# A change to a kernel

A Trainium2 kernel in raw Bass for eight cores. Each change is traced through the code before it is run; then its result is given, and at the end why.

## The inputs

From the reference program:

~~~python
kernel_name = 'mk_seq_postln_d1_jaxref_r8_e93d8a'
~~~

The reference program's inputs, by name, type and shape, before any split over the cores:

~~~text
L0_attn_x: float32 [2, 2048, 128]
L0_attn_W_in: float32 [128, 512]
L0_attn_conv_w: float32 [256, 1, 4]
L0_attn_conv_b: float32 [256]
L0_attn_W_x: float32 [256, 33]
L0_attn_A_log: float32 [256, 16]
L0_attn_D_param: float32 [256]
L0_attn_dt_bias: float32 [256]
L0_attn_W_out: float32 [256, 128]
L0_ffn_w_gate: float32 [352, 128]
L0_ffn_w_up: float32 [352, 128]
L0_ffn_w_down: float32 [128, 352]
~~~

## The kernel

This version passes the check below. Parts that the changes do not touch are left out, as marked.

~~~python
from contextlib import ExitStack
import concourse.bass as bass
from concourse import mybir
F32 = mybir.dt.float32
BF16 = mybir.dt.bfloat16
ALU = mybir.AluOpType
ACT = mybir.ActivationFunctionType
AX_X = mybir.AxisListType.X
P = 128
DM = 128
NH = 2
DI = NH * P
NS = 16
NTAP = 4
HALO = NTAP - 1
FI = 352
FJ = -(-FI // P)
FP = FJ * P
QB = 16
WCOLS = 2 * FP + FI
EPS = 1e-5
LOGIT_MAX = 40.0
MAGIC = float(2 ** 22)
LEAST = 1.5 * MAGIC
SHRINK = 1.0 - 2.0 ** -22
N_CORES = 8
T = 512
N_PRE_T = 3 * T
LEN = (T, 2 * T, T)
N_PRE = len(LEN) - 1
SEG = N_PRE
OFF = tuple(sum(LEN[:c]) for c in range(N_PRE + 1))
PIECES = tuple(n // T for n in LEN)
ALL_T = sum(LEN)
TT = T // P
GROUPS = tuple((t, t + 1) for t in range(TT))
Q_FIRST = tuple(lo * FI // QB for lo, _ in GROUPS)
VEC_STATES = ((12, 14), (0, 3, 6, 9, 12))
AT_CONV = (0, 13)
AT_Z = (1, 1)
AT_R = (4, 2)
AT_LESS = (8, 5)
AT_LESS2 = (10, 7)
AT_SILU = (5, 2)
AT_DT = (9, 5)
AT_MID = (10, 7)
AT_THIRD = (11, 9)
AT_CLAMP = (6, 3)
AT_SOFTPLUS = (10, 6)
AT_LAG = 11
AT_U = (11, 10)
AT_ZERO = 11
AT_TURN = 13
AT_KEEP = 1
FFN_ORDER = (0, 1, 2, 0, 0, 3, 1, 1, 2, 2, 0, 0, 3, 0, 0, 3, 1, 1, 0, 1, 0, 1, 0, 2, 3, 2, 1, 2,
             1, 2, 1, 3, 3, 2, 3, 2, 2, 0, 3, 0, 3, 0, 3, 0, 1, 0, 1, 1, 1, 2, 1, 2, 0, 2, 3, 0,
             3, 0, 3, 2, 1, 2, 1, 3, 1, 3, 2, 2, 3, 2, 3, 3, 0, 1, 0, 1, 2, 2, 3, 3, 3)
N_WEIGHT = 8
N_WIDE = N_WEIGHT // 2
N_BROW = 4
N_BWIDE = 2
N_CROW = 3
N_PROD = 3
N_H = 3
V_PROD = ((NS - 2, 1), (NS - 1, 0), (NS - 1, 1))
N_SPLIT = 3
ROWS = N_SPLIT * 2 * NS
LOOK = 2
LAG = 2
C_LATE = 1
WARM_UP = 9
WARM_HEAD = 20
WARM_X = (16, 0, 0, 0)
WARM_H = (4, 2, 2, 0)
QSTEPS = 8
Q_ABS = 5
PACK = {}
# ... lines 78 to 80 left out
PACK_COLS = sum(w for _, w in PACK.values())
def is_vec(c, s):
    return s in VEC_STATES[c]
def drives(c, s, half=NH - 1):
    done = sum(t < s + (half == NH - 1) for t in VEC_STATES[c]) * PIECES[c]
    return sum(len(VEC_STATES[b]) * PIECES[b] for b in range(c)) + done + (half < NH - 1)
def weighed(c, s, half=NH - 1):
    done = sum(t not in VEC_STATES[c] for t in range(s + (half == NH - 1))) * PIECES[c]
    return sum((NS - len(VEC_STATES[b])) * PIECES[b] for b in range(c)) + done + (half < NH - 1)
def sums(c, s, half=NH - 1):
    return NH * (c * NS + s) + half + 1
def last_vec(c, s):
    return max(((b, t) for b in range(N_PRE) for t in VEC_STATES[b] if (b, t) < (c, s)), default=None)
def mamba_ffn_program(nc, x_pre, x_seg, x_rows, pack, taps, w_in_d, w_out_d, w_ffn, out):
    ctx = ExitStack()
    with ctx:
        def sb(name, shape, dt=F32):
            return ctx.enter_context(nc.sbuf_tensor(name, shape, dt))
        def bank(name):
            return ctx.enter_context(nc.psum_tensor(name, [P, T], F32))
        def sem(name):
            return ctx.enter_context(nc.semaphore(name))
        packed = sb("packed", [P, PACK_COLS])
        def param(name, *shape):
            at, width = PACK[name]
            t = packed[:, at:at + width]
            return t.rearrange("p (h n) -> p h n", h=NH) if shape else t
        conv_bias, dt_b, d_skip, valid, ident, pick = (param(n) for n in ("conv_b", "dt_bias", "D", "valid", "eye", "pick"))
        a_log, w_x = param("A_log", NH), param("W_x", NH)
        w_in = sb("w_in", [P, 2 * DI])
        taps_bc = sb("taps_bc", [P, DI, NTAP])
        w_conv = sb("w_conv", [P, NTAP, DI])
        w_valid = sb("w_valid", [P, N_PRE_T // T, NH, 2 * NS])
# ... lines 114 to 123 left out
        seg_t = sb("seg_t", [P, HALO + T])
        xc = sb("xc", [P, NH, ALL_T])
        silu_z = sb("silu_z", [P, NH, T])
        pick_row = sb("pick_row", [ROWS, 2 * NS], BF16)
        neg_eye = sb("neg_eye", [(N_SPLIT - 1) * 2 * NS, 2 * NS], BF16)
        bc_rest = sb("bc_rest", [4 * NS, T])
        bc_parts = sb("bc_parts", [ROWS, ALL_T], BF16)
# ... lines 131 to 134 left out
        acc = sb("acc", [P, N_PRE, NH, NS])
# ... lines 136 to 156 left out
        def tokens(c, piece=None):
            if piece is None:
                return slice(OFF[c], OFF[c] + LEN[c])
            return slice(OFF[c] + piece * T, OFF[c] + (piece + 1) * T)
        def h_at(s, halves):
            return lag[:, halves, s % N_H * T:(s % N_H + 1) * T]
        def prod_at(s, halves):
            return dt[:, halves, s % N_PROD * T:(s % N_PROD + 1) * T]
        def c_row_at(s):
            return xc[:, 0, s % N_CROW * T:(s % N_CROW + 1) * T]
        def weight_at(c, s, half):
            if PIECES[c] == 2:
                return weight[:, s % N_WIDE * 2 + half]
            return weight[:, s % N_WEIGHT, half * T:(half + 1) * T]
        kd_banks = ctx.enter_context(nc.psum_tensor("kd_banks", [P, 4, T], F32))
        row_banks = ctx.enter_context(nc.psum_tensor("row_banks", [P, 4, T], F32))
        def wide(banks, first):
            return banks[:, first:first + 2].rearrange("p b t -> p (b t)")
        d_banks = kd_banks[:, 2:4]
        d_bank = [kd_banks[:, 2 + half] for half in range(NH)]
        b_bank = [row_banks[:, i] for i in range(N_BROW)]
        k_bank = [kd_banks[:, i] for i in range(2)]
        conv_bank = [k_bank, [wide(kd_banks, 0), wide(kd_banks, 2)], k_bank]
        r_bank = [k_bank[0], wide(kd_banks, 0), k_bank[0]]
        bc_bank = [k_bank[1], wide(kd_banks, 2), k_bank[1]]
        zero_bank = [b_bank[3], wide(kd_banks, 0)]
        def piece_of(bank, piece):
            return bank[:, piece * T:(piece + 1) * T]
        def row_bank(c, s):
            return wide(row_banks, s % N_BWIDE * 2) if PIECES[c] == 2 else b_bank[s % N_BROW]
        seg_b_bank, seg_c_bank = b_bank[0:2], b_bank[2:4]
        y_bank = k_bank
        tile_first, tile_second = (*d_bank, *b_bank[2:4]), (*b_bank[0:2], *k_bank)
        first_banks, second_banks = ([banks[lo:hi] for lo, hi in GROUPS] for banks in (tile_first, tile_second))
        def tile_at(banks, g, first=0):
            n = GROUPS[g][1] - GROUPS[g][0]
            return banks[:, first * n * P:(first + 1) * n * P]
# ... lines 194 to 216 left out
        xc_ready = sem("xc_ready")
        z_done = sem("z_done")
        z_ready = sem("z_ready")
        r_done = sem("r_done")
        bc_done = sem("bc_done")
        pick_ready = sem("pick_ready")
        neg_ready = sem("neg_ready")
        w_valid_ready = sem("w_valid_ready")
        bc_part = sem("bc_part")
        bc_high = sem("bc_high")
        bc_mid = sem("bc_mid")
        bc_ready = sem("bc_ready")
# ... lines 229 to 232 left out
        lag_ready = sem("lag_ready")
        u_ready = sem("u_ready")
        b_rep = sem("b_rep")
        drive_done = sem("drive_done")
        w_ready = sem("w_ready")
        z_weighted = sem("z_weighted")
        acc_done = sem("acc_done")
# ... lines 240 to 271 left out
        def _(sp):
            first = T + HALO
            for half in range(NH):
                at = slice(half * P, (half + 1) * P)
                sp.dma_start(w_in[:, at], w_in_d[:, at]).then_inc(conv_loaded[half], 16)
                sp.dma_start(taps_bc[:, at, :], taps[:, at, :].broadcast_to([P, P, NTAP])).then_inc(conv_loaded[half], 16)
                if half == 0:
                    sp.dma_start(pre_t[:, 0:first], x_pre[:, 0:first]).then_inc(first_loaded, 16)
                    sp.dma_start(packed[:, :], pack).then_inc(loaded, 16)
            sp.dma_start(w_raw[:, :], w_ffn).then_inc(ffn_loaded, 16)
            sp.dma_start(w_out[:, :, :], w_out_d).then_inc(ffn_loaded, 16)
            sp.dma_start(pre_t[:, first:], x_pre[:, first:]).then_inc(x_loaded, 16)
            sp.dma_start(seg_t[:, :], x_seg).then_inc(x_loaded, 16)
            sp.dma_start(w_in[:, DI:], w_in_d[:, DI:]).then_inc(x_loaded, 16)
            sp.dma_start(x_res[:, :, :], x_rows.rearrange("(t p) d -> p t d", p=P)).then_inc(res_loaded, 16)
            for (lo, hi), last_norm in zip(GROUPS, normed[1]):
                sp.wait_ge(last_norm, hi - lo)
                sp.dma_start(out[lo * P:hi * P, :].rearrange("(t p) d -> p t d", p=P),
                             out_rows[:, lo:hi]).then_inc(stored, 16)
            sp.wait_ge(stored, 16 * len(GROUPS))
        @block.tensor
        def _(pe):
            mm, turn = nc.tensor.matmul, nc.tensor.transpose
            def conv(c, half, piece, taps_from):
                if piece == 0 and taps_from == 0:
                    if c == 0:
                        pe.wait_ge(wc_ready, half + 1)
                    if c == 1 and half == 0:
                        pe.wait_ge(dt_ready, NH)
                        pe.wait_ge(bc_ready, 1)
                    if c == 1 and half == 1:
                        pe.wait_ge(x_loaded, 48)
                        pe.wait_ge(wc_ready, NH)
                    if c == SEG:
                        pe.wait_ge(lag_ready, N_PRE * NH)
                for tap in range(taps_from, taps_from + 2):
                    if c == SEG:
                        moving = seg_t[:, tap:tap + T]
                    else:
                        first = OFF[c] + piece * T + HALO - tap
                        moving = pre_t[:, first:first + T]
                    last = mm(piece_of(conv_bank[c][half], piece), w_conv[:, tap, half * P:(half + 1) * P], moving,
                              start=tap == 0, stop=tap == NTAP - 1)
                if taps_from + 2 == NTAP and piece + 1 == PIECES[c]:
                    last.then_inc(conv_done[half], 1)
            def z(half):
                pe.wait_ge(xc_ready, SEG * NH + half + 1)
                mm(k_bank[half][:, :], w_in[:, DI + half * P:DI + (half + 1) * P], seg_t[:, HALO:HALO + T],
                   start=True, stop=True).then_inc(z_done, 1)
            def r(c):
                if c == 0:
                    pe.wait_ge(loaded, 16)
                pe.wait_ge(xc_ready, (c + 1) * NH)
                if c == SEG:
                    pe.wait_ge(z_ready, 1)
                for piece in range(PIECES[c]):
                    for half in range(NH):
                        last = mm(piece_of(r_bank[c], piece), w_x[:, half, 2 * NS:2 * NS + 1].broadcast_to([P, P]),
                                  xc[:, half, tokens(c, piece)], start=half == 0, stop=half == NH - 1)
                last.then_inc(r_done, 1)
            def bc(c, parts):
                if c == SEG:
                    pe.wait_ge(z_ready, 2)
                if c == 0:
                    pe.wait_ge(w_valid_ready, 1)
                if c == 1 and parts == 1:
                    pe.wait_ge(neg_ready, 1)
                if parts > 0:
                    pe.wait_ge(bc_part, (c - 1) * (N_SPLIT - 1) + parts + 1)
                taken = slice((parts - 1) * 2 * NS, parts * 2 * NS)
                for piece in range(PIECES[c]):
                    to = piece_of(bc_bank[c], piece)[0:2 * NS]
                    if parts == 0:
                        for half in range(NH):
                            by = w_x[:, half, 0:2 * NS] if c == SEG else w_valid[:, OFF[c] // T + piece, half]
                            last = mm(to, by, xc[:, half, tokens(c, piece)], start=half == 0, stop=half == NH - 1)
                    else:
                        last = mm(to, neg_eye[taken, :], bc_parts[taken, tokens(c, piece)], start=False, stop=True,
                                  skip_group_check=True)
                last.then_inc(bc_done, 1)
            def row_read(c, s):
                if is_vec(c, s):
                    pe.wait_ge(drive_done, drives(c, s))
                else:
                    pe.wait_ge(acc_done, sums(c, s))
            def stay_warm(bank, products):
                last = None
                for _ in range(products):
                    last = mm(bank, zeros[:, 0:P], zeros[:, 0:bank.shape[-1]], start=True, stop=True)
                return last
            def zero_r():
                pe.wait_ge(dt_ready, 2 * NH)
                for piece in range(PIECES[1]):
                    last = stay_warm(piece_of(zero_bank[1], piece), 1)
                last.then_inc(d_zeroed, 1)
            def row(c, s):
                if s == 0:
                    pe.wait_ge(bc_ready, c + 1)
                if (c, s) == (0, 0):
                    pe.wait_ge(pick_ready, 1)
                if (c, s) == (0, 3):
                    pe.wait_ge(lag_ready, NH)
                if c == 0 and s >= N_BROW:
                    row_read(0, s - N_BROW)
                if c == 1 and s < N_BWIDE:
                    row_read(0, NS - N_BROW + 2 * s)
                    row_read(0, NS - N_BROW + 2 * s + 1)
                if c == 1 and s >= N_BWIDE:
                    row_read(1, s - N_BWIDE)
                for piece in range(PIECES[c]):
                    last = mm(piece_of(row_bank(c, s), piece), pick_row[:, s:s + 1].broadcast_to([ROWS, P]),
                              bc_parts[:, tokens(c, piece)], start=True, stop=True)
                last.then_inc(b_rep, 1)
            def turn_weights(n):
                pe.wait_ge(wq, QSTEPS)
                if n == 0:
                    pe.wait_ge(dt_ready, (SEG + 1) * NH)
                if n == 1:
                    pe.wait_ge(bc_ready, SEG + 1)
                if n == 2:
                    pe.wait_ge(w_kept, 1)
                for j in range(FJ):
                    last = turn(k_bank[n % 2][:, j * P:(j + 1) * P],
                                w_quant[:, (n * FJ + j) * P:(n * FJ + j + 1) * P], ident)
                last.then_inc(w_turned, 1)
            pe.wait_ge(zeros_ready, 1)
            stay_warm(zero_bank[0], WARM_UP).then_inc(d_zeroed, 1)
            pe.wait_ge(first_loaded, 16)
            for half in range(NH):
                conv(0, half, 0, 0)
                conv(0, half, 0, 2)
            r(0)
            bc(0, 0)
            conv(1, 1, 0, 0)
            conv(1, 1, 0, 2)
            conv(1, 1, 1, 0)
            conv(1, 1, 1, 2)
            for first in range(N_BROW):
                row(0, first)
            for s in range(NS):
                if s + N_BROW < NS:
                    row(0, s + N_BROW)
                if s == AT_CONV[0]: conv(1, 0, 0, 0)
                if s == AT_CONV[0] + 1: conv(1, 0, 0, 2)
                if s == AT_CONV[0] + 2: conv(1, 0, 1, 0)
                if s == AT_CONV[0] + 3: conv(1, 0, 1, 2)
                if s == AT_R[0]:
                    r(1)
                    bc(1, 0)
                if s == AT_LESS[0]: bc(1, 1)
                if s == AT_LESS2[0]: bc(1, 2)
                if s == AT_ZERO: zero_r()
                if s == AT_CONV[1]: conv(SEG, 0, 0, 0)
                if s == AT_CONV[1] + 1: conv(SEG, 0, 0, 2)
                if s == AT_CONV[1] + 2: conv(SEG, 1, 0, 0)
                if s == NS - N_BROW + 1: row(1, 0)
                if s == NS - N_BROW + 3: row(1, 1)
            for s in range(NS):
                if s + N_BWIDE < NS:
                    row(1, s + N_BWIDE)
                if s == 0: conv(SEG, 1, 0, 2)
                if (1, s) == AT_Z:
                    z(0)
                    z(1)
                if s == AT_R[1]:
                    r(SEG)
                    bc(SEG, 0)
                if s == AT_LESS[1]: bc(SEG, 1)
                if s == AT_LESS2[1]: bc(SEG, 2)
                if s == AT_TURN:
                    for part in range(3):
                        turn_weights(part)
            def seg_rows(s):
                for banks, first, at, read, reads, done in ((seg_b_bank, 0, s, sdrive_ready, NH, sb_rep),
                                                            (seg_c_bank, 2, NS + s, c_ready, 1, sc_rep)):
                    if s < 2:
                        row_read(N_PRE - 1, NS - N_BWIDE + first // 2)
                    else:
                        pe.wait_ge(read, (s - 1) * reads)
                    mm(banks[s % 2][:, :], pick_row[:, at:at + 1].broadcast_to([ROWS, P]), bc_parts[:, tokens(SEG)],
                       start=True, stop=True).then_inc(done, 1)
            def skip():
                pe.wait_ge(w_kept, 3)
                pe.wait_ge(skip_ready, 1)
                for half in range(NH):
                    mm(y_bank[half][:, :], skip_diag[:, half], xc[:, half, tokens(SEG)], start=True, stop=False)
# ... lines 458 to 492 left out
            def add_x1(g):
                pe.wait_ge(hid_ready[g], 1)
                mm(down_at[g], ident, x1[:, g], start=True, stop=False)
            def turn_qh(g):
                pe.wait_ge(qh[g], QSTEPS)
                for j in range(FJ):
                    last = turn(turn_h_at[g][:, j * P:(j + 1) * P], hid_q[:, g, j * P:(j + 1) * P], ident)
                last.then_inc(qh_turned[g], 1)
            def down(g):
                pe.wait_ge(qht[g], 1)
                for j in range(FJ):
                    last = mm(down_at[g], hid_qt[:, j, g * P:(g + 1) * P], down_t[:, j], start=False, stop=j == FJ - 1)
                last.then_inc(down_done[g], 1)
# ... lines 506 to 548 left out
        def _(act):
            fn = nc.scalar.activation
            def exp_tables():
                nc.scalar.preload_act_table_set("natural_log_exp_and_others")
            exp_tables()
            act.wait_ge(loaded, 16)
            fn(a_neg[:, :, :], a_log, ACT.Exp).then_inc(a_done, 1)
            act.wait_ge(a_done, 1)
            nc.scalar.mul(a_neg[:, :, :], a_neg[:, :, :], -1.0).then_inc(a_done, 1)
            def silu_x(c, half):
                act.wait_ge(conv_done[half], c + 1)
                fn(xc[:, half, tokens(c)], conv_bank[c][half], ACT.Silu, bias=conv_bias[:, half:half + 1]).then_inc(xc_ready, 1)
            def silu_of_z(half):
                act.wait_ge(z_done, half + 1)
                fn(silu_z[:, half], k_bank[half][:, :], ACT.Silu).then_inc(z_ready, 1)
            def take_bc(c, part):
                act.wait_ge(bc_done, (c - 1) * N_SPLIT + part + 2)
                nc.scalar.copy(bc_parts[part * 2 * NS:(part + 1) * 2 * NS, tokens(c)],
                               bc_bank[c][0:2 * NS]).then_inc(bc_part if part < N_SPLIT - 1 else bc_ready, 1)
            def log_exp(c):
                e = [dt[:, half, tokens(c)] for half in range(NH)]
                for half in range(NH):
                    act.wait_ge(v_ready, c * NH + half + 1)
                    fn(e[half], e[half], ACT.Exp).then_inc(sp_exp, 1)
                for half in range(NH):
                    act.wait_ge(sp_exp, c * NH + half + 1)
                    fn(e[half], e[half], ACT.Ln, bias=1.0).then_inc(sp_ln, 1)
            def weights(c, s):
                if c == 0 and s >= N_WEIGHT:
# ... lines 578 to 587 left out
            def keep_weights(n):
                act.wait_ge(w_turned, n + 1)
                to = (gate_t[:, :], up_t[:, :], down_t[:, :, :].rearrange("p j d -> p (j d)"))[n]
                nc.scalar.copy(to, k_bank[n % 2][:, 0:FP]).then_inc(w_kept, 1)
# ... lines 592 to 627 left out
            def take_c(s):
                act.wait_ge(sc_rep, s + 1)
                if s >= N_CROW:
                    act.wait_ge(prod_ready, s - N_CROW + 1)
                nc.scalar.copy(c_row_at(s), seg_c_bank[s % 2][:, :]).then_inc(c_ready, 1)
# ... lines 633 to 638 left out
            def magnitude(q, n, to):
                act.wait_ge(q, Q_ABS - 1)
                fn(to, n, ACT.Abs, scale=MAGIC).then_inc(q, 1)
            def abs_x(g):
                at = slice(Q_FIRST[g] * QB, Q_FIRST[g] * QB + DM)
                magnitude(qx[g], q_n[:, at], q_m[:, at])
            def abs_h(g):
                at = slice(Q_FIRST[g] * QB, Q_FIRST[g] * QB + FI)
                magnitude(qh[g], q_n[:, at], q_m[:, at])
            def keep_qx(g):
                act.wait_ge(qx_turned[g], 1)
                nc.scalar.copy(x1_qt[:, g * P:(g + 1) * P], turn_x_at[g]).then_inc(qxt[g], 1)
            def silu_gate(g):
                act.wait_ge(gate_done[g], 1)
                fn(gate[:, g], gate_at[g][0], ACT.Silu).then_inc(gate_ready[g], 1)
            def keep_qh(g):
                act.wait_ge(qh_turned[g], 1)
                nc.scalar.copy(hid_qt[:, :, g * P:(g + 1) * P],
                               turn_h_at[g].rearrange("p (j t) -> p j t", t=P)).then_inc(qht[g], 1)
# ... lines 658 to 694 left out
        def quantise(engine, ops, step, q, src, tiles, width, dst, first=0):
            blocks = tiles * width // QB
            n_, m_ = (t[:, first * QB:(first + blocks) * QB] for t in (q_n, q_m))
            scale, inv = (t[:, first:first + blocks] for t in (q_scale, q_inv))
            def spread(t):
                return t.unsqueeze(2).broadcast_to([P, blocks, QB])
            def by_block(t):
                return t.rearrange("p (b k) -> p b k", k=QB)
            if step > 1:
                engine.wait_ge(q, step - 1)
            if step == 1:
                ops.tensor_reduce(scale, by_block(src), AX_X, ALU.max, apply_absolute_value=True).then_inc(q, 1)
            if step == 2:
                ops.tensor_scalar(scale, scale, 1.0 / 6.0, 1e-12, ALU.mult, ALU.max).then_inc(q, 1)
            if step == 3:
                ops.reciprocal(inv, scale).then_inc(q, 1)
            if step == 4:
                ops.scalar_tensor_tensor(by_block(n_), by_block(src), SHRINK, spread(inv), ALU.mult,
                                         ALU.mult).then_inc(q, 1)
            if step == 6:
                ops.scalar_tensor_tensor(n_, m_, LEAST, n_, ALU.max, ALU.subtract).then_inc(q, 1)
            if step == 7:
                ops.scalar_tensor_tensor(n_, m_, LEAST, n_, ALU.max, ALU.subtract).then_inc(q, 1)
            if step == 8:
                ops.tensor_tensor(dst, n_.rearrange("p (t b k) -> p t b k", t=tiles, k=QB),
                                spread(scale).rearrange("p (t b) k -> p t b k", t=tiles), ALU.mult).then_inc(q, 1)
# ... lines 721 to 728 left out
        def _(vec):
            V = nc.vector
            def quantise_weights(step):
                if step == 1:
                    vec.wait_ge(ffn_loaded, 16 * n_ffn_loads)
                quantise(vec, V, step, wq, w_raw, 1, WCOLS, w_quant[:, 0:WCOLS].rearrange("p (t b k) -> p t b k", t=1, k=QB))
# ... lines 735 to 738 left out
                quantise(vec, V, step, qx[g], x1[:, lo:hi].rearrange("p t d -> p (t d)"), hi - lo, DM,
                         x1_q[:, lo:hi].rearrange("p t (b k) -> p t b k", k=QB), Q_FIRST[g])
            def clamp(c):
                vec.wait_ge(r_done, c + 1)
                for half in range(NH):
                    V.tensor_scalar(dt[:, half, tokens(c)], r_bank[c], dt_b[:, half:half + 1], LOGIT_MAX,
                                    ALU.add, ALU.min).then_inc(v_ready, 1)
            def softplus(c):
                for half in range(NH):
                    vec.wait_ge(sp_ln, c * NH + half + 1)
                    V.scalar_tensor_tensor(dt[:, half, tokens(c)], r_bank[c], dt_b[:, half:half + 1],
                                           dt[:, half, tokens(c)], ALU.add, ALU.max).then_inc(dt_ready, 1)
            def run_lag(c):
                if c == 0:
                    vec.wait_ge(lag0_ready, 1)
                vec.wait_ge(d_zeroed, c + 1)
                for half in range(NH):
                    vec.wait_ge(dt_ready, c * NH + half + 1)
                    if c > 0:
                        vec.wait_ge(lag_ready, (c - 1) * NH + half + 1)
                    V.tensor_tensor_scan(lag[:, half, 1 + OFF[c]:1 + OFF[c] + LEN[c]], zero_bank[c],
                                         dt[:, half, tokens(c)], lag[:, half, OFF[c]:OFF[c] + 1],
                                         ALU.max, ALU.add).then_inc(lag_ready, 1)
            def drive_step(c, s, half):
                if half == 0:
                    vec.wait_ge(b_rep, c * NS + s + 1)
                    vec.wait_ge(u_ready, c + 1)
                    if last_vec(c, s) is None:
                        vec.wait_ge(bc_ready, 2)
                    else:
                        vec.wait_ge(acc_done, sums(*last_vec(c, s)))
                if PIECES[c] == 1:
                    row = row_bank(c, s).unsqueeze(1).broadcast_to([P, NH, T])
                    V.tensor_tensor(d_banks, u[:, :, tokens(c)], row, ALU.mult).then_inc(drive_done, 1)
                else:
                    if half == 1:
                        vec.wait_ge(acc_done, sums(c, s, 0))
                    V.tensor_tensor(wide(kd_banks, 2), u[:, half, tokens(c)], row_bank(c, s),
                                    ALU.mult).then_inc(drive_done, 1)
            def sum_step(c, s):
                for half in range(NH):
                    if is_vec(c, s):
                        if half == 1 and PIECES[c] == 2:
                            drive_step(c, s, 1)
                        vec.wait_ge(w_ready, sums(c, s, half))
                        vec.wait_ge(drive_done, drives(c, s, half if PIECES[c] == 2 else NH - 1))
                        by = wide(kd_banks, 2) if PIECES[c] == 2 else d_bank[half]
                    else:
                        vec.wait_ge(b_rep, c * NS + s + 1)
                        vec.wait_ge(z_weighted, weighed(c, s, half if PIECES[c] == 2 else NH - 1))
                        by = row_bank(c, s)
                    w = weight_at(c, s, half)
                    V.scalar_tensor_tensor(w, w, 1.0, by, ALU.mult, ALU.mult,
                                           accum_out=acc[:, c, half, s:s + 1]).then_inc(acc_done, 1)
            def first_state():
                vec.wait_ge(acc_done, NH * NS * N_PRE)
                V.tensor_tensor(h0[:, :, :], acc[:, 0], acc[:, 1], ALU.add).then_inc(h0_step, 1)
            def seg_drive_step(s, half):
                if s == 0 and half == 0:
                    vec.wait_ge(u_ready, SEG + 1)
                    vec.wait_ge(acc_done, sums(*last_vec(SEG, 0)))
                vec.wait_ge(sb_rep, s + 1)
                if s > 0:
                    vec.wait_ge(h_ready, NH * (s - 1) + half + 1)
                V.tensor_tensor(d_bank[half], u[:, half, tokens(SEG)], seg_b_bank[s % 2],
                                ALU.mult).then_inc(sdrive_ready, 1)
            def scan_step(s, half):
                if s == 0 and half == 0:
# ... lines 807 to 813 left out
            def weigh_h(s, half):
                vec.wait_ge(c_ready, s + 1)
                vec.wait_ge(h_ready, NH * s + half + 1)
                vec.wait_ge(summed, NH * (s - N_PROD + 1))
                V.tensor_tensor(prod_at(s, half), h_at(s, half), c_row_at(s), ALU.mult).then_inc(v_prod_ready, 1)
# ... lines 819 to 825 left out
            def norm_stats(g, which):
                vec.wait_ge((out_done, down_done)[which][g], 1)
                V.bn_stats(stats[:, which, g], (out_at, down_at)[which][g]).then_inc(bn[which][g], 1)
            def norm_aggregate(g, which):
                vec.wait_ge(bn[which][g], 1)
                for t in range(*GROUPS[g]):
                    last = V.bn_aggr(mean_var[:, which, t], stats[:, which, t])
                last.then_inc(mv[which][g], 1)
            def norm_apply_last(g):
                vec.wait_ge(rstd_ready[1][g], 1)
                V.tensor_scalar(out_rows[:, g], down_at[g], mean_var[:, 1, g, 0:1], rstd[:, 1, g:g + 1],
                                ALU.subtract, ALU.mult).then_inc(normed[1][g], 1)
            def hidden(g, t):
                vec.wait_ge(up_done[t], 1)
                vec.wait_ge(gate_ready[t], 1)
                V.tensor_tensor(hid[:, t], gate[:, t], up_at[g][t - GROUPS[g][0]], ALU.mult).then_inc(hid_ready[t], 1)
# ... lines 842 to 874 left out
            rest = bc_rest[2 * NS:4 * NS, 0:LEN[0]]
            vec.wait_ge(bc_done, 1)
            V.tensor_copy(high, k_bank[1][0:2 * NS, 0:LEN[0]]).then_inc(bc_part, 1)
            vec.wait_ge(bc_part, 1)
            V.tensor_tensor(rest, k_bank[1][0:2 * NS, 0:LEN[0]], high, ALU.subtract).then_inc(bc_high, 1)
            softplus(0)
            run_lag(0)
            vec.wait_ge(bc_mid, 1)
            V.tensor_tensor(low, rest, mid, ALU.subtract).then_inc(bc_ready, 1)
            for c in range(N_PRE):
                for s in range(NS):
                    ahead = divmod(c * NS + s + 1, NS)
                    if ahead[0] < N_PRE and is_vec(*ahead):
                        drive_step(*ahead, 0)
                    sum_step(c, s)
                    n = c + 1
                    if s == AT_CLAMP[c]: clamp(n)
                    if s == AT_SOFTPLUS[c]: softplus(n)
                    if n < SEG and s == AT_LAG: run_lag(n)
            for half in range(NH):
                seg_drive_step(0, half)
            first_state()
# ... lines 897 to 909 left out
        def _(pool):
            G = nc.gpsimd
            G.memset(zeros[:, :], 0.0).then_inc(zeros_ready, 1)
            G.memset(minus_half[:, :], -0.5).then_inc(fills, 1)
            G.memset(eps[:, :], EPS).then_inc(fills, 1)
            G.memset(w_quant[:, WCOLS:], 0.0).then_inc(fills, 1)
            G.memset(hid_q[:, :, FI:], 0.0).then_inc(fills, 1)
            def dt_times_x(c):
                pool.wait_ge(dt_ready, (c + 1) * NH)
                pool.wait_ge(xc_ready, (c + 1) * NH)
                to, step, x = (t[:, :, tokens(c)] for t in (u, dt, xc))
                G.tensor_tensor(to, step, x, ALU.mult).then_inc(u_ready, 1)
            def weigh_u(c, s):
                pool.wait_ge(u_ready, c + 1)
                if PIECES[c] == 1:
                    pool.wait_ge(w_ready, sums(c, s))
                    w = weight[:, s % N_WEIGHT].rearrange("p (h t) -> p h t", h=NH)
                    G.tensor_tensor(w, w, u[:, :, tokens(c)], ALU.mult).then_inc(z_weighted, 1)
                    return
                for half in range(NH):
                    pool.wait_ge(w_ready, sums(c, s, half))
                    w = weight_at(c, s, half)
                    G.tensor_tensor(w, w, u[:, half, tokens(c)], ALU.mult).then_inc(z_weighted, 1)
            def weigh_h(s):
                pool.wait_ge(c_ready, s + 1)
                pool.wait_ge(h_ready, NH * (s + 1))
                if s >= N_PROD:
                    pool.wait_ge(summed, NH * (s - N_PROD + 1))
                halves = [half for half in range(NH) if (s, half) not in V_PROD]
                if halves:
                    at = slice(halves[0], halves[-1] + 1)
                    row = c_row_at(s).unsqueeze(1).broadcast_to([P, len(halves), T])
                    G.tensor_tensor(prod_at(s, at), h_at(s, at), row, ALU.mult).then_inc(prod_ready, 1)
            def inverse_deviation(g, which):
                lo, hi = GROUPS[g]
                pool.wait_ge(mv[which][g], 1)
                to = rstd[:, which, lo:hi]
                G.tensor_tensor(to, mean_var[:, which, lo:hi, 1], eps[:, lo:hi], ALU.add).then_inc(var[which][g], 1)
                pool.wait_ge(var[which][g], 1)
                G.tensor_tensor(to, to, minus_half[:, lo:hi], ALU.pow).then_inc(rstd_ready[which][g], 1)
                if (g, which) != (len(GROUPS) - 1, 1):
                    pool.wait_ge(rstd_ready[which][g], 1)
                    G.tensor_scalar(shift[:, which, lo:hi], mean_var[:, which, lo:hi, 0], rstd[:, which, lo:hi], -1.0,
                                    ALU.mult, ALU.mult).then_inc(shift_ready[which][g], 1)
            pool.wait_ge(fills, 4)
            dt_times_x(0)
            for c in range(N_PRE):
                for s in range(NS):
                    if not is_vec(c, s):
                        weigh_u(c, s)
                    if s == AT_U[c]: dt_times_x(c + 1)
            for s in range(NS):
                weigh_h(s)
            for g in range(len(GROUPS)):
                inverse_deviation(g, 0)
            for g in range(len(GROUPS)):
                inverse_deviation(g, 1)
def kernel(**inputs):
# ... lines 968 to 975 left out
    def by_channel(a):
        return a.reshape(NH, P, -1).transpose(1, 0, 2).reshape(P, -1)
# ... lines 978 to 990 left out
    pick[0:N_SPLIT * 2 * NS] = np.tile(np.eye(2 * NS, dtype=np.float32), (N_SPLIT, 1))
    in_maps = []
    for core in range(N_CORES):
# ... lines 994 to 1002 left out
        parts = {"conv_b": by_channel(arrays["attn_conv_b"]), "dt_bias": by_channel(arrays["attn_dt_bias"]),
                 "D": by_channel(arrays["attn_D_param"]), "valid": valid, "A_log": by_channel(arrays["attn_A_log"]),
                 "W_x": by_channel(arrays["attn_W_x"]), "eye": np.eye(P, dtype=np.float32), "pick": pick}
# ... lines 1006 to 1009 left out
    args = [nc.dram_tensor("in_" + n, in_maps[0][n].shape, F32, kind="ExternalInput").ap() for n in order]
    out = nc.dram_tensor("out", (T, DM), F32, kind="ExternalOutput").ap()
# ... lines 1012 to 1016 left out
~~~

## The check

Each version is built for the chip and then run in the instruction-level simulator with its race detector on. The run must end, and the outputs must be finite and agree with the reference within bounds. A version can fail by a data race, a semaphore race, a deadlock, NaN or inf, wrong values, a read of memory that it has not written, or a refusal by the build. The simulator fills memory that was never written with NaN and refuses most reads of bytes that still belong to an earlier tile. The race detector takes semaphore waits and drains, with what follows from them, as order. Queue order serves between TensorE's matmuls and transposes, except in the row-tile case below; on another engine it does not order a compute instruction's write after an earlier compute instruction's read, whatever the distance. It also counts as data races, when nothing orders them, two engines on one PSUM bank and 32-partition quadrant, reads included; two matmuls from different row tiles of one tiling mode into one bank and quadrant; and two Pool instructions in which different Q7 cores both read or both write the same 16 partitions, the cores being counted from each operand's start partition. A wait on an engine's compute instruction covers its earlier compute instructions. Most reads of SBUF or PSUM bytes last written under another tensor's name are refused, padding included.

## Change 1, to the kernel above

~~~diff
--- before.py
+++ after.py
@@ -35,30 +35,31 @@
 TT = T // P
 GROUPS = tuple((t, t + 1) for t in range(TT))
 Q_FIRST = tuple(lo * FI // QB for lo, _ in GROUPS)
-VEC_STATES = ((12, 14), (0, 3, 6, 9, 12))
-AT_CONV = (0, 13)
-AT_Z = (1, 1)
-AT_R = (4, 2)
-AT_LESS = (8, 5)
-AT_LESS2 = (10, 7)
-AT_SILU = (5, 2)
-AT_DT = (9, 5)
-AT_MID = (10, 7)
-AT_THIRD = (11, 9)
-AT_CLAMP = (6, 3)
-AT_SOFTPLUS = (10, 6)
-AT_LAG = 11
-AT_U = (11, 10)
-AT_ZERO = 11
-AT_TURN = 13
+VEC_STATES = ((0, 4, 8, 12), (1, 4, 8, 11, 14))
+AT_TAPS = 0
+AT_SEG_TAPS = 0
+AT_Z = 4
+AT_R = (4, 6)
+AT_BC = (6, 7)
+AT_LESS = (9, 9)
+AT_LESS2 = (11, 11)
+AT_SILU = (8, 7)
+AT_DT = (11, 10)
+AT_MID = (12, 12)
+AT_THIRD = (13, 13)
+AT_CLAMP = (6, 7)
+AT_SOFTPLUS = (8, 9)
+AT_LAG = 9
+AT_U = (10, 11)
+AT_ZERO = 8
+AT_TURN = 14
 AT_KEEP = 1
 FFN_ORDER = (0, 1, 2, 0, 0, 3, 1, 1, 2, 2, 0, 0, 3, 0, 0, 3, 1, 1, 0, 1, 0, 1, 0, 2, 3, 2, 1, 2,
              1, 2, 1, 3, 3, 2, 3, 2, 2, 0, 3, 0, 3, 0, 3, 0, 1, 0, 1, 1, 1, 2, 1, 2, 0, 2, 3, 0,
              3, 0, 3, 2, 1, 2, 1, 3, 1, 3, 2, 2, 3, 2, 3, 3, 0, 1, 0, 1, 2, 2, 3, 3, 3)
 N_WEIGHT = 8
 N_WIDE = N_WEIGHT // 2
-N_BROW = 4
-N_BWIDE = 2
+N_BROW = 2
 N_CROW = 3
 N_PROD = 3
 N_H = 3
@@ -174,16 +175,18 @@
             return banks[:, first:first + 2].rearrange("p b t -> p (b t)")
         d_banks = kd_banks[:, 2:4]
         d_bank = [kd_banks[:, 2 + half] for half in range(NH)]
-        b_bank = [row_banks[:, i] for i in range(N_BROW)]
+        b_bank = [row_banks[:, i] for i in range(4)]
         k_bank = [kd_banks[:, i] for i in range(2)]
         conv_bank = [k_bank, [wide(kd_banks, 0), wide(kd_banks, 2)], k_bank]
         r_bank = [k_bank[0], wide(kd_banks, 0), k_bank[0]]
         bc_bank = [k_bank[1], wide(kd_banks, 2), k_bank[1]]
         zero_bank = [b_bank[3], wide(kd_banks, 0)]
+        drive_banks = [row_banks[:, 2:4], kd_banks[:, 2:4]]
+        drive_wide = wide(kd_banks, 2)
         def piece_of(bank, piece):
             return bank[:, piece * T:(piece + 1) * T]
         def row_bank(c, s):
-            return wide(row_banks, s % N_BWIDE * 2) if PIECES[c] == 2 else b_bank[s % N_BROW]
+            return wide(row_banks, s % N_BROW * 2) if PIECES[c] == 2 else b_bank[s % N_BROW]
         seg_b_bank, seg_c_bank = b_bank[0:2], b_bank[2:4]
         y_bank = k_bank
         tile_first, tile_second = (*d_bank, *b_bank[2:4]), (*b_bank[0:2], *k_bank)
@@ -219,6 +222,7 @@
         z_ready = sem("z_ready")
         r_done = sem("r_done")
         bc_done = sem("bc_done")
+        rest_done = sem("rest_done")
         pick_ready = sem("pick_ready")
         neg_ready = sem("neg_ready")
         w_valid_ready = sem("w_valid_ready")
@@ -292,8 +296,8 @@
         @block.tensor
         def _(pe):
             mm, turn = nc.tensor.matmul, nc.tensor.transpose
-            def conv(c, half, piece, taps_from):
-                if piece == 0 and taps_from == 0:
+            def conv(c, half, piece, taps):
+                if piece == 0 and taps[0] == 0:
                     if c == 0:
                         pe.wait_ge(wc_ready, half + 1)
                     if c == 1 and half == 0:
@@ -304,7 +308,7 @@
                         pe.wait_ge(wc_ready, NH)
                     if c == SEG:
                         pe.wait_ge(lag_ready, N_PRE * NH)
-                for tap in range(taps_from, taps_from + 2):
+                for tap in taps:
                     if c == SEG:
                         moving = seg_t[:, tap:tap + T]
                     else:
@@ -312,43 +316,37 @@
                         moving = pre_t[:, first:first + T]
                     last = mm(piece_of(conv_bank[c][half], piece), w_conv[:, tap, half * P:(half + 1) * P], moving,
                               start=tap == 0, stop=tap == NTAP - 1)
-                if taps_from + 2 == NTAP and piece + 1 == PIECES[c]:
+                if taps[-1] + 1 == NTAP and piece + 1 == PIECES[c]:
                     last.then_inc(conv_done[half], 1)
             def z(half):
-                pe.wait_ge(xc_ready, SEG * NH + half + 1)
-                mm(k_bank[half][:, :], w_in[:, DI + half * P:DI + (half + 1) * P], seg_t[:, HALO:HALO + T],
+                pe.wait_ge(acc_done, sums(*last_vec(1, AT_Z + 1)))
+                mm(d_bank[half], w_in[:, DI + half * P:DI + (half + 1) * P], seg_t[:, HALO:HALO + T],
                    start=True, stop=True).then_inc(z_done, 1)
-            def r(c):
+            def r(c, piece):
                 if c == 0:
                     pe.wait_ge(loaded, 16)
                 pe.wait_ge(xc_ready, (c + 1) * NH)
-                if c == SEG:
-                    pe.wait_ge(z_ready, 1)
-                for piece in range(PIECES[c]):
-                    for half in range(NH):
-                        last = mm(piece_of(r_bank[c], piece), w_x[:, half, 2 * NS:2 * NS + 1].broadcast_to([P, P]),
-                                  xc[:, half, tokens(c, piece)], start=half == 0, stop=half == NH - 1)
+                for half in range(NH):
+                    last = mm(piece_of(r_bank[c], piece), w_x[:, half, 2 * NS:2 * NS + 1].broadcast_to([P, P]),
+                              xc[:, half, tokens(c, piece)], start=half == 0, stop=half == NH - 1)
                 last.then_inc(r_done, 1)
-            def bc(c, parts):
-                if c == SEG:
-                    pe.wait_ge(z_ready, 2)
+            def bc(c, piece):
                 if c == 0:
                     pe.wait_ge(w_valid_ready, 1)
-                if c == 1 and parts == 1:
+                for half in range(NH):
+                    by = w_x[:, half, 0:2 * NS] if c == SEG else w_valid[:, OFF[c] // T + piece, half]
+                    last = mm(piece_of(bc_bank[c], piece)[0:2 * NS], by, xc[:, half, tokens(c, piece)],
+                              start=half == 0, stop=half == NH - 1)
+                last.then_inc(bc_done, 1)
+            def less(c, part):
+                if c == 1 and part == 1:
                     pe.wait_ge(neg_ready, 1)
-                if parts > 0:
-                    pe.wait_ge(bc_part, (c - 1) * (N_SPLIT - 1) + parts + 1)
-                taken = slice((parts - 1) * 2 * NS, parts * 2 * NS)
+                pe.wait_ge(bc_part, (c - 1) * (N_SPLIT - 1) + part + 1)
+                taken = slice((part - 1) * 2 * NS, part * 2 * NS)
                 for piece in range(PIECES[c]):
-                    to = piece_of(bc_bank[c], piece)[0:2 * NS]
-                    if parts == 0:
-                        for half in range(NH):
-                            by = w_x[:, half, 0:2 * NS] if c == SEG else w_valid[:, OFF[c] // T + piece, half]
-                            last = mm(to, by, xc[:, half, tokens(c, piece)], start=half == 0, stop=half == NH - 1)
-                    else:
-                        last = mm(to, neg_eye[taken, :], bc_parts[taken, tokens(c, piece)], start=False, stop=True,
-                                  skip_group_check=True)
-                last.then_inc(bc_done, 1)
+                    last = mm(piece_of(bc_bank[c], piece)[0:2 * NS], neg_eye[taken, :], bc_parts[taken, tokens(c, piece)],
+                              start=False, stop=True, skip_group_check=True)
+                last.then_inc(rest_done, 1)
             def row_read(c, s):
                 if is_vec(c, s):
                     pe.wait_ge(drive_done, drives(c, s))
@@ -369,15 +367,13 @@
                     pe.wait_ge(bc_ready, c + 1)
                 if (c, s) == (0, 0):
                     pe.wait_ge(pick_ready, 1)
-                if (c, s) == (0, 3):
-                    pe.wait_ge(lag_ready, NH)
-                if c == 0 and s >= N_BROW:
-                    row_read(0, s - N_BROW)
-                if c == 1 and s < N_BWIDE:
-                    row_read(0, NS - N_BROW + 2 * s)
-                    row_read(0, NS - N_BROW + 2 * s + 1)
-                if c == 1 and s >= N_BWIDE:
-                    row_read(1, s - N_BWIDE)
+                if s >= N_BROW:
+                    row_read(c, s - N_BROW)
+                if (c, s) == (1, 0):
+                    row_read(0, NS - 2)
+                    row_read(0, NS - 1)
+                if (c, s) == (1, 1):
+                    pe.wait_ge(acc_done, sums(*last_vec(1, 0)))
                 for piece in range(PIECES[c]):
                     last = mm(piece_of(row_bank(c, s), piece), pick_row[:, s:s + 1].broadcast_to([ROWS, P]),
                               bc_parts[:, tokens(c, piece)], start=True, stop=True)
@@ -398,46 +394,43 @@
             stay_warm(zero_bank[0], WARM_UP).then_inc(d_zeroed, 1)
             pe.wait_ge(first_loaded, 16)
             for half in range(NH):
-                conv(0, half, 0, 0)
-                conv(0, half, 0, 2)
-            r(0)
+                conv(0, half, 0, range(NTAP))
+            r(0, 0)
             bc(0, 0)
-            conv(1, 1, 0, 0)
-            conv(1, 1, 0, 2)
-            conv(1, 1, 1, 0)
-            conv(1, 1, 1, 2)
-            for first in range(N_BROW):
-                row(0, first)
+            conv(1, 1, 0, range(NTAP))
+            conv(1, 1, 1, range(NTAP))
+            for s in range(N_BROW):
+                row(0, s)
             for s in range(NS):
                 if s + N_BROW < NS:
                     row(0, s + N_BROW)
-                if s == AT_CONV[0]: conv(1, 0, 0, 0)
-                if s == AT_CONV[0] + 1: conv(1, 0, 0, 2)
-                if s == AT_CONV[0] + 2: conv(1, 0, 1, 0)
-                if s == AT_CONV[0] + 3: conv(1, 0, 1, 2)
-                if s == AT_R[0]:
-                    r(1)
-                    bc(1, 0)
-                if s == AT_LESS[0]: bc(1, 1)
-                if s == AT_LESS2[0]: bc(1, 2)
+                if s == AT_TAPS: conv(1, 0, 0, range(0, 2))
+                if s == AT_TAPS + 1: conv(1, 0, 0, range(2, 4))
+                if s == AT_TAPS + 2: conv(1, 0, 1, range(0, 2))
+                if s == AT_TAPS + 3: conv(1, 0, 1, range(2, 4))
+                if s == AT_R[0]: r(1, 0)
+                if s == AT_R[0] + 1: r(1, 1)
+                if s == AT_BC[0]: bc(1, 0)
+                if s == AT_BC[0] + 1: bc(1, 1)
+                if s == AT_LESS[0]: less(1, 1)
+                if s == AT_LESS2[0]: less(1, 2)
                 if s == AT_ZERO: zero_r()
-                if s == AT_CONV[1]: conv(SEG, 0, 0, 0)
-                if s == AT_CONV[1] + 1: conv(SEG, 0, 0, 2)
-                if s == AT_CONV[1] + 2: conv(SEG, 1, 0, 0)
-                if s == NS - N_BROW + 1: row(1, 0)
-                if s == NS - N_BROW + 3: row(1, 1)
+                if s == NS - 2: row(1, 1)
+            row(1, 0)
             for s in range(NS):
-                if s + N_BWIDE < NS:
-                    row(1, s + N_BWIDE)
-                if s == 0: conv(SEG, 1, 0, 2)
-                if (1, s) == AT_Z:
+                if s + N_BROW < NS:
+                    row(1, s + N_BROW)
+                if s == AT_SEG_TAPS: conv(SEG, 0, 0, range(0, 2))
+                if s == AT_SEG_TAPS + 1: conv(SEG, 0, 0, range(2, 4))
+                if s == AT_SEG_TAPS + 2: conv(SEG, 1, 0, range(0, 2))
+                if s == AT_SEG_TAPS + 3: conv(SEG, 1, 0, range(2, 4))
+                if s == AT_Z:
                     z(0)
                     z(1)
-                if s == AT_R[1]:
-                    r(SEG)
-                    bc(SEG, 0)
-                if s == AT_LESS[1]: bc(SEG, 1)
-                if s == AT_LESS2[1]: bc(SEG, 2)
+                if s == AT_R[1]: r(SEG, 0)
+                if s == AT_BC[1]: bc(SEG, 0)
+                if s == AT_LESS[1]: less(SEG, 1)
+                if s == AT_LESS2[1]: less(SEG, 2)
                 if s == AT_TURN:
                     for part in range(3):
                         turn_weights(part)
@@ -445,7 +438,7 @@
                 for banks, first, at, read, reads, done in ((seg_b_bank, 0, s, sdrive_ready, NH, sb_rep),
                                                             (seg_c_bank, 2, NS + s, c_ready, 1, sc_rep)):
                     if s < 2:
-                        row_read(N_PRE - 1, NS - N_BWIDE + first // 2)
+                        row_read(N_PRE - 1, NS - N_BROW + first // 2)
                     else:
                         pe.wait_ge(read, (s - 1) * reads)
                     mm(banks[s % 2][:, :], pick_row[:, at:at + 1].broadcast_to([ROWS, P]), bc_parts[:, tokens(SEG)],
@@ -560,9 +553,12 @@
                 fn(xc[:, half, tokens(c)], conv_bank[c][half], ACT.Silu, bias=conv_bias[:, half:half + 1]).then_inc(xc_ready, 1)
             def silu_of_z(half):
                 act.wait_ge(z_done, half + 1)
-                fn(silu_z[:, half], k_bank[half][:, :], ACT.Silu).then_inc(z_ready, 1)
+                fn(silu_z[:, half], d_bank[half], ACT.Silu).then_inc(z_ready, 1)
             def take_bc(c, part):
-                act.wait_ge(bc_done, (c - 1) * N_SPLIT + part + 2)
+                if part == 0:
+                    act.wait_ge(bc_done, sum(PIECES[0:c + 1]))
+                else:
+                    act.wait_ge(rest_done, (c - 1) * (N_SPLIT - 1) + part)
                 nc.scalar.copy(bc_parts[part * 2 * NS:(part + 1) * 2 * NS, tokens(c)],
                                bc_bank[c][0:2 * NS]).then_inc(bc_part if part < N_SPLIT - 1 else bc_ready, 1)
             def log_exp(c):
@@ -739,7 +735,7 @@
                 quantise(vec, V, step, qx[g], x1[:, lo:hi].rearrange("p t d -> p (t d)"), hi - lo, DM,
                          x1_q[:, lo:hi].rearrange("p t (b k) -> p t b k", k=QB), Q_FIRST[g])
             def clamp(c):
-                vec.wait_ge(r_done, c + 1)
+                vec.wait_ge(r_done, sum(PIECES[0:c + 1]))
                 for half in range(NH):
                     V.tensor_scalar(dt[:, half, tokens(c)], r_bank[c], dt_b[:, half:half + 1], LOGIT_MAX,
                                     ALU.add, ALU.min).then_inc(v_ready, 1)
@@ -763,33 +759,34 @@
                 if half == 0:
                     vec.wait_ge(b_rep, c * NS + s + 1)
                     vec.wait_ge(u_ready, c + 1)
-                    if last_vec(c, s) is None:
+                    if (c, s) == (0, VEC_STATES[0][0]):
+                        vec.wait_ge(lag_ready, NH)
+                    elif (c, s) == (1, VEC_STATES[1][0]):
                         vec.wait_ge(bc_ready, 2)
                     else:
                         vec.wait_ge(acc_done, sums(*last_vec(c, s)))
+                    if (c, last_vec(c, s)) == (1, last_vec(1, AT_Z + 1)):
+                        vec.wait_ge(z_ready, NH)
                 if PIECES[c] == 1:
                     row = row_bank(c, s).unsqueeze(1).broadcast_to([P, NH, T])
-                    V.tensor_tensor(d_banks, u[:, :, tokens(c)], row, ALU.mult).then_inc(drive_done, 1)
+                    V.tensor_tensor(drive_banks[c], u[:, :, tokens(c)], row, ALU.mult).then_inc(drive_done, 1)
                 else:
                     if half == 1:
                         vec.wait_ge(acc_done, sums(c, s, 0))
-                    V.tensor_tensor(wide(kd_banks, 2), u[:, half, tokens(c)], row_bank(c, s),
+                    V.tensor_tensor(drive_wide, u[:, half, tokens(c)], row_bank(c, s),
                                     ALU.mult).then_inc(drive_done, 1)
-            def sum_step(c, s):
-                for half in range(NH):
-                    if is_vec(c, s):
-                        if half == 1 and PIECES[c] == 2:
-                            drive_step(c, s, 1)
-                        vec.wait_ge(w_ready, sums(c, s, half))
-                        vec.wait_ge(drive_done, drives(c, s, half if PIECES[c] == 2 else NH - 1))
-                        by = wide(kd_banks, 2) if PIECES[c] == 2 else d_bank[half]
-                    else:
-                        vec.wait_ge(b_rep, c * NS + s + 1)
-                        vec.wait_ge(z_weighted, weighed(c, s, half if PIECES[c] == 2 else NH - 1))
-                        by = row_bank(c, s)
-                    w = weight_at(c, s, half)
-                    V.scalar_tensor_tensor(w, w, 1.0, by, ALU.mult, ALU.mult,
-                                           accum_out=acc[:, c, half, s:s + 1]).then_inc(acc_done, 1)
+            def sum_half(c, s, half):
+                if is_vec(c, s):
+                    vec.wait_ge(w_ready, sums(c, s, half))
+                    vec.wait_ge(drive_done, drives(c, s, half if PIECES[c] == 2 else NH - 1))
+                    by = drive_wide if PIECES[c] == 2 else drive_banks[c][:, half]
+                else:
+                    vec.wait_ge(b_rep, c * NS + s + 1)
+                    vec.wait_ge(z_weighted, weighed(c, s, half if PIECES[c] == 2 else NH - 1))
+                    by = row_bank(c, s)
+                w = weight_at(c, s, half)
+                V.scalar_tensor_tensor(w, w, 1.0, by, ALU.mult, ALU.mult,
+                                       accum_out=acc[:, c, half, s:s + 1]).then_inc(acc_done, 1)
             def first_state():
                 vec.wait_ge(acc_done, NH * NS * N_PRE)
                 V.tensor_tensor(h0[:, :, :], acc[:, 0], acc[:, 1], ALU.add).then_inc(h0_step, 1)
@@ -881,16 +878,24 @@
             run_lag(0)
             vec.wait_ge(bc_mid, 1)
             V.tensor_tensor(low, rest, mid, ALU.subtract).then_inc(bc_ready, 1)
-            for c in range(N_PRE):
-                for s in range(NS):
-                    ahead = divmod(c * NS + s + 1, NS)
-                    if ahead[0] < N_PRE and is_vec(*ahead):
-                        drive_step(*ahead, 0)
-                    sum_step(c, s)
-                    n = c + 1
-                    if s == AT_CLAMP[c]: clamp(n)
-                    if s == AT_SOFTPLUS[c]: softplus(n)
-                    if n < SEG and s == AT_LAG: run_lag(n)
+            drive_step(0, 0, 0)
+            for s in range(NS):
+                if s + 1 < NS and is_vec(0, s + 1):
+                    drive_step(0, s + 1, 0)
+                sum_half(0, s, 0)
+                sum_half(0, s, 1)
+                if s == AT_CLAMP[0]: clamp(1)
+                if s == AT_SOFTPLUS[0]: softplus(1)
+                if s == AT_LAG: run_lag(1)
+            for s in range(NS):
+                sum_half(1, s, 0)
+                if is_vec(1, s):
+                    drive_step(1, s, 1)
+                elif s + 1 < NS and is_vec(1, s + 1):
+                    drive_step(1, s + 1, 0)
+                sum_half(1, s, 1)
+                if s == AT_CLAMP[1]: clamp(SEG)
+                if s == AT_SOFTPLUS[1]: softplus(SEG)
             for half in range(NH):
                 seg_drive_step(0, half)
             first_state()
~~~

### Trace

1. The diff, in order.
 - Constants: `VEC_STATES` becomes (0,4,8,12) and (1,4,8,11,14). The `AT_*` slots move, `AT_Z` becomes the int 4, and `N_BROW` falls from 4 to 2 while `N_BWIDE` goes.
 - Banks: `drive_banks` is rows 2-3 for c=0 and kd 2-3 for c=1. `drive_wide` is kd 2-3. `row_bank` uses rows 0-1 singly for c=0, and pairs {0,1} or {2,3} for c=1.
 - Semaphore `rest_done` is new.
 - PE: `conv` takes a tap range, `z` goes to kd 2-3, and `r` and `bc` run per piece. `less` is split off, `row` has new waits, and the schedule issues `row(1, 1)` at s=14 with `row(1, 0)` after the loop.
 - `seg_rows` uses `N_BROW`.
 - ACT: `silu_of_z` reads `d_bank`, and `take_bc` waits on two semaphores.
 - Vector: `clamp` has a new count, `drive_step` new waits, `sum_half` replaces `sum_step`, and the loops are rewritten.

2. Counts of `r_done`, `bc_done`, `rest_done`. `r` is called 1, 2 and 1 times, so the totals are 1, 3, 4. `clamp(1)` waits `sum(PIECES[0:2])` = 3 and `clamp(SEG)` waits 4. `take_bc(c, 0)` waits the same totals on `bc_done`. `rest_done` reaches 1, 2 for c=1 and 3, 4 for SEG; `(c - 1) * 2 + part` gives 1, 2, 3, 4. These agree.

3. Counts of `drive_done`. For c=0, states 0, 4, 8, 12 give 1 to 4. `drives(1, 1, 0)` = 4+0+1 = 5, `drives(1, 1, 1)` = 6, and `drives(1, 14, 1)` = 14. The loop issues them in that order: at s=0 of c=1 `drive_step(1, 1, 0)`, at s=1 `drive_step(1, 1, 1)`. `weighed(1, 0, 0)` = 12+0+1 = 13, and Pool makes 12 increments in c=0. These agree.

4. Is row bank 3 free for drive (0,0)? PE warms it, `run_lag(0)` reads it after `d_zeroed` 1, and the drive waits `lag_ready, NH`. Closed. Drive (0,4) waits `acc_done` sums(0,0) = 2, covering both reads of the previous drive. Drive (0,12) waits 18. The output is [P,2,T] on fp32 PSUM, with one PSUM input and one SBUF input, which is legal.

5. Row banks in c=0. PE trip s=0: `row(0, 2)` waits `drive_done` 1 for bank 0. Trip s=6: `row(0, 8)` waits `row_read(0, 6)`, `acc_done` 14. Trip s=13: `row(0, 15)` waits `row_read(0, 13)`, `acc_done` 28. Every reader is covered.

6. kd banks in c=0. `conv(1, 0)` waits `dt_ready` 2 and `bc_ready` 1, so the readers of kd 0 and kd 1 are done. `r(1, 0)` and `bc(1, 0)` follow `xc_ready` 4, hence after both Silu reads. `zero_r` waits `dt_ready` 4, past `softplus(1)`. Drive (1,1) writes kd 2-3 after `bc_ready` 2, past ACT's last copy. Closed.

7. Could PE and Vector block each other? At PE s=8 `zero_r` needs `softplus(1)`. Vector reaches that at s=8, needing rows up to (0,9), which PE has issued. `run_lag(1)` needs `d_zeroed` 2, which then comes. ACT's placement of its steps is left out, so nothing is claimed there.

8. `row(1, 1)` at s=14 writes row banks 2-3. It waits `acc_done` sums(0,12) = 26, which covers the last reads of drive (0,12). The bank is free. Its moving data is `bc_parts[:, tokens(1)]`, however, and the wait is `if s == 0: pe.wait_ge(bc_ready, c + 1)`, so state 1 does not wait for `bc_ready` 2. PE has only waited `bc_part` 3, that is high and mid; the third slice comes from ACT at `AT_THIRD`. Does `acc_done` 28 imply it? Only if ACT issues that copy before a weight needed by state 13 or an earlier one, and that placement is left out. This stays a possible race.

9. What does `b_rep` count now? Each `row` ends with `last.then_inc(b_rep, 1)`. After `row(0, 15)` it is 16. At s=14 PE issues `row(1, 1)`, making it 17. After the loop comes `row(1, 0)`, making it 18. Consumers still use `c * NS + s + 1`, so state (1,0) waits for 17.

10. Is that closed elsewhere? State 0 is not in `VEC_STATES[1]`, so `sum_half(1, 0, 0)` waits `b_rep` 17 and `z_weighted` 13, then reads `row_bank(1, 0)` = row banks 0-1. `b_rep` 17 comes from `row(1, 1)`, an earlier PE instruction; it covers nothing later. `z_weighted` 13 comes from Pool after `u_ready` 2 and `w_ready`, neither of which PE's row feeds. `drive_step(1, 1, 0)`, which waits 18, is issued after this sum.

11. When does `row(1, 0)` run? It waits `row_read(0, 14)` = `acc_done` 30 and `row_read(0, 15)` = 32. 32 is the increment of `sum_half(0, 15, 1)`, directly before `sum_half(1, 0, 0)` on Vector. The matmuls into row banks 0-1 and Vector's read of the same banks are thus both released around that point with no edge between them. This is also PE writing against Vector reading in one bank and quadrant, which the Trainium skill's PSUM page calls a collision. `sum_half(1, 0, 1)` comes after `drive_step(1, 1, 0)` and its 18, so only half 0 is exposed.

12. Later c=1 rows. `row(1, 2)` makes `b_rep` 19 = 16+2+1, so state 2 onward agrees. `row(1, 2)` waits `row_read(1, 0)`, `acc_done` 34. Closed.

13. `z` at s=4 waits sums(1,4) = 42 before writing kd 2-3. The next drive there, (1,8), has `last_vec` (1,4) = `last_vec(1, 5)`, so it waits `z_ready` 2. `seg_rows` waits for the readers of (1,14) and (1,15). Both close. ACT's calls of `silu_of_z` are left out.

14. Weighing: the swapped issue order of `row(1, 1)` and `row(1, 0)` against an unchanged `b_rep` count leaves the read in `sum_half(1, 0, 0)` unordered on every schedule. The missing `bc_ready` 2 is a possible second race of the same kind. The forecast is a data race on row banks 0-1 between PE and Vector.

Verdict before the run: it fails with a data race (chance of passing: 3 in 100).

### Result

The version failed with a data race.

~~~text
RaceCondition: Single-core race (core 0)
READ(bc_parts) without proper synchronization with prior op WRITE(bc_parts) which is Activation instruction #48, but this READ is only synchronized with Activation instructions through #47.
Prior Instruction I-595 : ACT TensorCopy wait:S[rest_done]>=2 out=[dt.bfloat16@bc_parts_set+131584:[[2048, 32], [1, 1024]]] in=[dt.float32@kd_banks_set+1024:[[2048, 32], [1, 1024]]]  update:S[bc_ready]++1
Current Instruction I-176 :  PE Matmult wait:S[acc_done]>=26 out=[dt.float32@row_banks_set+1024:[[2048, 128], [1, 512]]] in=[dt.bfloat16@bc_parts_set+512:[[2048, 96], [1, 512]], dt.bfloat16@pick_row_set+1:[[32, 96], [0, 128]]] start_tensor_calc=True stop_tensor_calc=True tile_size=(128, 128) tile_position=(0, 0) 
~~~

## Trying a fix

Step 8 found it: I-176 is `row(1, 1)`, holding only `acc_done` 26; I-595 is the third slice's copy, making `bc_ready` 2. That wait belongs there. Steps 9 to 11 found the other slip: `sum_half(1, 0, 0)` needs `b_rep` 18, since the rows are issued swapped.

~~~diff
--- before.py
+++ after.py
@@ -374,4 +374,5 @@
                     row_read(0, NS - 1)
                 if (c, s) == (1, 1):
+                    pe.wait_ge(bc_ready, 2)
                     pe.wait_ge(acc_done, sums(*last_vec(1, 0)))
                 for piece in range(PIECES[c]):
@@ -782,5 +783,5 @@
                     by = drive_wide if PIECES[c] == 2 else drive_banks[c][:, half]
                 else:
-                    vec.wait_ge(b_rep, c * NS + s + 1)
+                    vec.wait_ge(b_rep, c * NS + max(s, c) + 1)
                     vec.wait_ge(z_weighted, weighed(c, s, half if PIECES[c] == 2 else NH - 1))
                     by = row_bank(c, s)
~~~

`bc_ready` 2 puts all three slices before `row(1, 1)`. It needs `less(1, 2)`, issued at PE trip 11, so no cycle shows in the printed lines. `max(s, c)` raises only state (1,0)'s count, to 18; `row(1, 0)` needs `acc_done` 32, already issued by then. ACT's left-out slots for `silu_of_z` and the copies could still hide another race or a deadlock, but passing is more likely. Chance of passing: 85 in 100.

The patched version passed the check.

The run confirms that the added wait and the raised count fit together without a deadlock; it was not run on a chip. It does not prove the `b_rep` hunk, which was never tested alone. The patch cures the fault and keeps the early `row(1, 1)`. That row, and PE behind it, may now wait for the third split. Widening `if s == 0:` in `row` to cover (1, 1) would serve as well. "holding only `acc_done` 26" names the row's own wait; PE had already met 28 in `row(0, 15)`.

## Why change 1 failed

The deciding rule is that a wait held by an earlier instruction of the same engine covers the later ones, but not the reverse. In the passing kernel `row(1, 0)` came first on PE, so its `bc_ready` wait covered `row(1, 1)`, and `b_rep` 17 counted the row that state 0 reads.

Another rule decides the second slip, which no message showed: a count reached by an earlier instruction says nothing of a later one.

The Trainium skill's overview likewise says that engines run in parallel and synchronise only through semaphores. A chip could read a stale third split and give slightly or wholly wrong rows (not run).

The trace in hindsight. The trace led with a race that the message does not report. Step 8 found the reported one, but step 14 ranked it as "a possible second race". Step 8 left open whether `acc_done` 28 covers the copy, because ACT's placement is left out; the message settles that it does not.

The race of steps 9 to 11 follows from the code, though no message shows it. The patched version waits for `b_rep` 18 there.

Step 7 is false where it says "needing rows up to (0,9)". State 9 is not in `VEC_STATES[0]`, so Vector at s=8 needs rows through (0,8), `b_rep` 9. Its conclusion holds, since PE has issued that row.

To carry over. When a change reorders calls of a helper whose waits depend on its arguments, such as `if s == 0`, check which call now runs first and whether it still meets the wait for every operand. Check also that consumers of a counted semaphore still match the new issue order.
